# A change to a kernel

A Trainium2 kernel in raw Bass. Each change is traced through the code before it is run; then its result is given, and at the end why.

## The inputs

The reference program's inputs, by name, type and shape:

~~~text
x: float32 [8, 128, 256]
ctx_2048: float32 [8, 128, 256]
L0_xattn_ssm_kernel: float32 [16, 256]
L0_xattn_D: float32 [16]
L0_ffn_wq_gate: int32 [704, 256]
L0_ffn_s_gate: float32 [704]
L0_ffn_wq_up: int32 [704, 256]
L0_ffn_s_up: float32 [704]
L0_ffn_wq_down: int32 [256, 704]
L0_ffn_s_down: float32 [256]
~~~

## The kernel

This version passes the check below. Parts that the changes do not touch are left out, as marked.

~~~python
from contextlib import ExitStack
import concourse.bass as bass
from concourse import mybir
F32 = mybir.dt.float32
F32R = mybir.dt.float32r
F16 = mybir.dt.float16
I32 = mybir.dt.int32
ALU = mybir.AluOpType
ACT = mybir.ActivationFunctionType
P = 128
B, H, C, L = 8, 16, 8, 256
HID = 704
ZERO_POINT = 128.0
EPS = 1e-5
HALVES = L // P
EXT = C + C // 2
PAIRS = C * (C // 2) + C // 2
COLS = B * PAIRS
TILE_HEADS = P // (B * C)
BLOCK_HEADS = 2 * TILE_HEADS
TILES = H // TILE_HEADS
BLOCKS = H // BLOCK_HEADS
ROWS = 2 * P
CHUNKS = -(-HID // P)
CHANNEL = B * TILE_HEADS
SPARE = 3 * CHANNEL
BACK = 4 * P + SPARE
CROSS = BACK + 3 * (P + SPARE)
TERMS = CROSS + P
SLOT_AT = [0, P, 2 * P, 3 * P, BACK, BACK + P + SPARE, BACK + 2 * (P + SPARE), CROSS]
def view(ap, offset, dims):
    return bass.AP(ap.tensor, ap.offset + offset, [list(ap.ap[0])] + [list(d) for d in dims])
def chunk_size(t):
    return min(P, HID - t * P)
def build(nc, x, ctx_ext, taps, skip, wg_t, s_gate, wu_t, s_up, wd_t, s_down, taps_pad, out):
    with ExitStack() as ctx:
        def sb(name, shape, dt=F32):
            return ctx.enter_context(nc.sbuf_tensor(name, shape, dt))
        def sem(name):
            return ctx.enter_context(nc.semaphore(name))
        x_sb = sb("x_sb", [P, TILES, L])
        k_ext = sb("k_ext", [P, H, HALVES, EXT * B])
        products = sb("products", [P, H, HALVES * COLS])
        toeplitz = sb("toeplitz", [P, BLOCK_HEADS, L])
        taps_sb = sb("taps_sb", [H, P + L])
        skip_all = sb("skip_all", [P, H])
        anti = sb("anti", [P, P])
        skip_sb = sb("skip_sb", [H, 1])
        ident = sb("ident", [P, P])
        q_rows = sb("q_rows", [P, 2, L])
        q_ext = sb("q_ext", [P, 2, TILE_HEADS * HALVES * EXT * B])
        terms = sb("terms", [P, 2, HALVES * TERMS])
        ident16 = sb("ident16", [P, P], F16)
        f_rows = sb("f_rows", [P, 2, L])
        f_row_parts = sb("f_row_parts", [P, 2, 2, L], F16)
        f_parts = sb("f_parts", [P, 2, HALVES, ROWS], F16)
# ... lines 57 to 65 left out
        wg_int = sb("wg_int", [P, HALVES, HID], I32)
        wu_int = sb("wu_int", [P, HALVES, HID], I32)
        wd_int = sb("wd_int", [P, CHUNKS, L], I32)
        wg = sb("wg", [P, HALVES, HID], F16)
        wu = sb("wu", [P, HALVES, HID], F16)
        wd = sb("wd", [P, CHUNKS, L], F32R)
        sg_sb = sb("sg_sb", [P, CHUNKS])
        su_sb = sb("su_sb", [P, CHUNKS])
        sd_sb = sb("sd_sb", [P, L])
# ... lines 75 to 79 left out
        BANK = 512
        conv = [ctx.enter_context(nc.psum_tensor(f"conv{n}", [P, 2 * BANK], F32)) for n in range(2)]
        HALF0 = BANK - COLS
        turn = ctx.enter_context(nc.psum_tensor("turn", [P, BANK], F32))
        turn16 = turn[:, :].bitcast(F16).rearrange("p (n c l) -> p n c l", n=4, c=HALVES)[:, 0:2]
        gate_up = [ctx.enter_context(nc.psum_tensor(f"gate_up{n}", [P, 2, ROWS], F32)) for n in range(2)]
        down = ctx.enter_context(nc.psum_tensor("down", [P, 2, L], F32))
        taps_loaded = sem("taps_loaded")
        taps_ready = sem("taps_ready")
        taps_stored = sem("taps_stored")
        windows_loaded = [sem("window0_loaded"), sem("windows_loaded")]
        skip_loaded = sem("skip_loaded")
        windows_ready = sem("windows_ready")
        toeplitz_loaded = [sem(f"toeplitz_loaded{s}") for s in range(BLOCK_HEADS)]
        x0_loaded, x_loaded = sem("x0_loaded"), sem("x_loaded")
        k_loaded = [sem("k_head0_loaded"), sem("k_block0_loaded"), sem("k_loaded")]
        w_loaded = sem("w_loaded")
        w_ready = sem("w_ready")
        ident_zeroed, ident_ready, anti_ready = sem("ident_zeroed"), sem("ident_ready"), sem("anti_ready")
        first_made = sem("first_made")
        made = sem("made")
        conv_done = sem("conv_done")
# ... lines 102 to 105 left out
        q_rstd = sem("q_rstd")
        q_normed = sem("q_normed")
        q_turned = sem("q_turned")
        q_ready = sem("q_ready")
        terms_ready = sem("terms_ready")
        summed = sem("summed")
        x1_steps = sem("x1_steps")
# ... lines 113 to 115 left out
        f_turned = sem("f_turned")
        f_ready = sem("f_ready")
# ... lines 118 to 128 left out
        def wait(eng, semaphore, per_block, block, offset):
            credit = 1 if semaphore in credited else 0
            if not isinstance(block, int) or per_block * block + offset > 0:
                eng.wait_ge(semaphore, block * per_block + (offset + credit))
        def wait_place(eng, semaphore, per_block, block, offset):
            wait(eng, semaphore, per_block, block, offset if isinstance(block, int) else max(offset, 0))
        def multiply_pairs(eng, n, done):
            k = k_ext[:, bass.ds(n, 1)]
            o = products[:, bass.ds(n, 1)]
            eng.tensor_tensor(
                view(o, 0, [[COLS, HALVES], [C * B, 4], [1, C * B]]),
                view(k, 0, [[EXT * B, HALVES], [0, 4], [1, C * B]]),
                view(k, 0, [[EXT * B, HALVES], [B, 4], [1, C * B]]), ALU.mult)
            eng.tensor_tensor(
                view(o, 4 * C * B, [[COLS, HALVES], [1, 4 * B]]),
                view(k, 0, [[EXT * B, HALVES], [1, 4 * B]]),
                view(k, 4 * B, [[EXT * B, HALVES], [1, 4 * B]]), ALU.mult).then_inc(done, 1)
        def subtract_high(eng, i, t):
            m = chunk_size(t)
            wait(eng, h_hi_ready, CHUNKS, i, t + 1)
            wait_place(eng, chunk_down, CHUNKS, i, t + 1 - CHUNKS)
            eng.tensor_tensor(h_lo[0:m, t, :], hidden[0:m, t, :], h_hi[0:m, t, :],
                              ALU.subtract).then_inc(h_lo_ready, 1)
        def add_ffn(eng, i, r):
            x1 = x_sb[:, bass.ds(i * 2 + r, 1), :]
            wait(eng, out_scaled, 2, i, r + 1)
            eng.tensor_tensor(x1, x1, ffn_out[:, r:r + 1, :], ALU.add).then_inc(out_ready, 1)
# ... lines 156 to 162 left out
        def _(sp):
            def load_toeplitz(i, s):
                src = bass.AP(taps_pad.tensor, (i * BLOCK_HEADS + s) * (P + L) + 1, [[1, P], [1, L]])
                sp.dma_start(toeplitz[:, s, :], src).then_inc(toeplitz_loaded[s], 16)
            def store(i, r):
                wait(sp, out_ready, 2, i, r + 1)
                sp.dma_start(out_at(i, r), x_at(i, r)).then_inc(out_stored, 16)
            def out_at(i, r):
                return out[bass.ds((i * 2 + r) * P, P), :]
            def x_at(i, r):
                return x_sb[:, bass.ds(i * 2 + r, 1), :]
            sp.dma_start(k_ext[:, 0:1], ctx_ext[:, 0:1]).then_inc(k_loaded[0], 16)
            sp.dma_start(skip_all[:, :], skip.rearrange("h a -> (h a)").partition_broadcast(P)).then_inc(skip_loaded, 16)
            sp.dma_start(k_ext[:, 1:BLOCK_HEADS], ctx_ext[:, 1:BLOCK_HEADS]).then_inc(k_loaded[1], 16)
            sp.dma_start(toeplitz[:, 1:, :],
                         bass.AP(taps.tensor, P + L + 1, [[1, P], [P + L, BLOCK_HEADS - 1], [1, L]]))\
                .then_inc(windows_loaded[1], 16)
            sp.dma_start(taps_sb[:, :], taps).then_inc(taps_loaded, 16)
            sp.dma_start(skip_sb[:, :], skip).then_inc(taps_loaded, 16)
            sp.dma_start(k_ext[:, BLOCK_HEADS:], ctx_ext[:, BLOCK_HEADS:]).then_inc(k_loaded[2], 16)
            sp.dma_start(x_sb[:, 2:TILES, :], x[ROWS:, :].rearrange("(t p) l -> p t l", p=P)).then_inc(x_loaded, 16)
            sp.wait_ge(taps_ready, 1)
            sp.dma_start(taps_pad, taps_sb[:, :]).then_inc(taps_stored, 16)
            full = (CHUNKS - 1) * P
            sp.dma_start(wg_int[:, :, :], wg_t.rearrange("(c p) n -> p c n", p=P)).then_inc(w_loaded, 16)
            sp.dma_start(wu_int[:, :, :], wu_t.rearrange("(c p) n -> p c n", p=P)).then_inc(w_loaded, 16)
            sp.dma_start(wd_int[:, 0:CHUNKS - 1, :],
                         wd_t[0:full, :].rearrange("(t p) n -> p t n", p=P)).then_inc(w_loaded, 16)
            sp.dma_start(wd_int[0:HID - full, CHUNKS - 1, :], wd_t[full:HID, :]).then_inc(w_loaded, 16)
            sp.dma_start(sg_sb[:, :], s_gate).then_inc(w_loaded, 16)
            sp.dma_start(su_sb[:, :], s_up).then_inc(w_loaded, 16)
            sp.dma_start(sd_sb[:, :], s_down.partition_broadcast(P)).then_inc(w_loaded, 16)
            def reload(i):
                for s in range(BLOCK_HEADS):
                    wait(sp, conv_done, BLOCK_HEADS, i, s + 1)
                    load_toeplitz(i + 1, s)
            sp.wait_ge(taps_stored, 16)
            reload(0)
            with sp.Fori(1, BLOCKS - 1) as i:
                reload(i)
                store(i - 1, 0)
                store(i - 1, 1)
            for i in range(BLOCKS - 2, BLOCKS):
                store(i, 0)
                store(i, 1)
            sp.wait_ge(out_stored, 16 * TILES)
        @block.gpsimd
        def _(pool):
# ... lines 211 to 219 left out
            nc.gpsimd.affine_select(out=ident[:, :], in_=ident[:, :], compare_op=ALU.not_equal, fill=1.0,
                                    base=0, pattern=[[-1, P]], channel_multiplier=1).then_inc(ident_ready, 1)
            pool.wait_ge(ident_ready, 1)
            nc.gpsimd.tensor_copy(ident16[:, :], ident[:, :]).then_inc(ident_ready, 1)
            def root(base, power, result, done):
                nc.gpsimd.tensor_tensor(result, base, power, ALU.pow).then_inc(done, 1)
            def root_q(tiles, count):
                pool.wait_ge(q_variance, count)
                root(variance_q[:, tiles], minus_half[:, tiles], rstd_q[:, tiles], q_rstd)
            def root_f(i, r):
                wait(pool, x1_steps, 8, i, 4 * r + 4)
                wait(pool, f_normed, 2, i, r - 1)
                root(variance_f[:, r:r + 1], minus_half[:, 0:1], rstd_f[:, r:r + 1], f_rstd)
            def step(i, ffn, current, following):
                n = BLOCK_HEADS * i + BLOCK_HEADS
                if following:
                    multiply_pairs(nc.gpsimd, n, made)
                if ffn:
                    subtract_high(nc.gpsimd, i - 1, 0)
                    subtract_high(nc.gpsimd, i - 1, 1)
                if following:
                    multiply_pairs(nc.gpsimd, n + 1, made)
                if ffn:
                    subtract_high(nc.gpsimd, i - 1, 2)
                    subtract_high(nc.gpsimd, i - 1, 3)
                    subtract_high(nc.gpsimd, i - 1, 4)
                if following:
                    multiply_pairs(nc.gpsimd, n + 2, made)
                if isinstance(i, int) and i == 0:
                    root_q(slice(2, TILES), 2)
                if current:
                    root_f(i, 0)
                if ffn:
                    subtract_high(nc.gpsimd, i - 1, 5)
                if following:
                    multiply_pairs(nc.gpsimd, n + 3, made)
                if current:
                    root_f(i, 1)
                if ffn:
                    add_ffn(nc.gpsimd, i - 1, 0)
                    add_ffn(nc.gpsimd, i - 1, 1)
            root_q(slice(0, 2), 1)
            pool.wait_ge(k_loaded[1], 16)
            multiply_pairs(nc.gpsimd, 2, made)
            multiply_pairs(nc.gpsimd, 3, made)
            pool.wait_ge(k_loaded[2], 16)
            step(0, False, True, True)
            with pool.Fori(1, BLOCKS - 1) as i:
                step(i, True, True, True)
            step(BLOCKS - 1, True, True, False)
        @block.scalar
        def _(act):
            def evict_q(i, r):
                wait(act, q_turned, 2, i, r + 1)
                wait(act, terms_ready, BLOCK_HEADS, i, 2 * r + 2 - BLOCK_HEADS)
                o, src = q_ext[:, r, :], turn[:, :]
                half, head = EXT * B, HALVES * EXT * B
                nc.scalar.activation(
                    view(o, 0, [[head, TILE_HEADS], [half, HALVES], [1, C * B]]),
                    view(src, 0, [[1, TILE_HEADS], [P, HALVES], [TILE_HEADS, C * B]]), ACT.Copy)
                nc.scalar.activation(
                    view(o, C * B, [[head, TILE_HEADS], [half, HALVES], [1, 4 * B]]),
                    view(src, 0, [[1, TILE_HEADS], [P, HALVES], [TILE_HEADS, 4 * B]]),
                    ACT.Copy).then_inc(q_ready, 1)
            def evict_f(i, r):
                wait(act, f_turned, 2, i, r + 1)
                nc.scalar.activation(f_parts[:, :, :, r * P:(r + 1) * P], turn16, ACT.Copy).then_inc(f_ready, 1)
            def gate(i, t):
                m = chunk_size(t)
                wait(act, gate_up_done, CHUNKS, i, t + 1)
                wait_place(act, hidden_ready, CHUNKS, i, t + 1 - CHUNKS)
                nc.scalar.activation(gate_act[0:m, t, :], gate_up_of(i, t)[0:m, 0, :], ACT.Silu,
                                     scale=sg_sb[0:m, t:t + 1]).then_inc(gate_act_ready, 1)
            def hidden_high(i, t):
                m = chunk_size(t)
                wait(act, hidden_ready, CHUNKS, i, t + 1)
                wait_place(act, chunk_down, CHUNKS, i, t + 1 - CHUNKS)
                nc.scalar.activation(h_hi[0:m, t, :], hidden[0:m, t, :], ACT.Copy).then_inc(h_hi_ready, 1)
            def convert_weights():
                act.wait_ge(w_loaded, 7 * 16)
                nc.scalar.activation(wg[:, :, :], wg_int[:, :, :], ACT.Copy, bias=-ZERO_POINT)
                nc.scalar.activation(wu[:, :, :], wu_int[:, :, :], ACT.Copy, bias=-ZERO_POINT)
                nc.scalar.activation(wd[:, 0:CHUNKS - 1, :], wd_int[:, 0:CHUNKS - 1, :], ACT.Copy, bias=-ZERO_POINT)
                m = chunk_size(CHUNKS - 1)
                nc.scalar.activation(wd[0:m, CHUNKS - 1, :], wd_int[0:m, CHUNKS - 1, :], ACT.Copy,
                                     bias=-ZERO_POINT).then_inc(w_ready, 1)
            def step(i, ffn, current, following):
                if ffn:
                    gate(i - 1, 0)
                if current:
                    evict_q(i, 1)
                if ffn:
                    gate(i - 1, 1)
                    hidden_high(i - 1, 0)
                    hidden_high(i - 1, 1)
                    for t in range(2, CHUNKS):
                        gate(i - 1, t)
                        hidden_high(i - 1, t)
                if following:
                    evict_q(i + 1, 0)
                if current:
                    evict_f(i, 0)
                    evict_f(i, 1)
            act.dma_start(toeplitz[:, 0, :], bass.AP(taps.tensor, 1, [[1, P], [1, L]])).then_inc(windows_loaded[0], 16)
            act.dma_start(x_sb[:, 0:2, :], x[0:ROWS, :].rearrange("(t p) l -> p t l", p=P)).then_inc(x0_loaded, 16)
            nc.scalar.preload_act_table(ACT.Silu)
            evict_q(0, 0)
            evict_q(0, 1)
            convert_weights()
            evict_q(1, 0)
            evict_f(0, 0)
            evict_f(0, 1)
            with act.Fori(1, BLOCKS - 1) as i:
                step(i, True, True, True)
            step(BLOCKS - 1, True, True, False)
            step(BLOCKS, True, False, False)
        @block.vector
        def _(dve):
            def first_window(s):
                dve.scalar_tensor_tensor(out=toeplitz[:, s, 0:P], in0=anti[:, :], scalar=skip_all[:, s:s + 1],
                                         in1=toeplitz[:, s, 0:P], op0=ALU.mult, op1=ALU.add).then_inc(windows_ready, 1)
            def tile_of(i, r):
                return x_sb[:, bass.ds(i * 2 + r, 1), :].rearrange("p t l -> p (t l)")
            def variances_q(tiles, count):
                for t in tiles:
                    last = dve.bn_stats(stats_q[:, t, :], x_sb[:, t, :])
                last.then_inc(q_stats, 1)
                dve.wait_ge(q_stats, count)
                for t in tiles:
                    last = dve.bn_aggr(moments_q[:, t, :], stats_q[:, t, :])
                last.then_inc(q_moments, 1)
                dve.wait_ge(q_moments, count)
                dve.tensor_scalar(variance_q[:, tiles[0]:tiles[-1] + 1],
                                  view(moments_q[:, tiles[0], :], 1, [[2, len(tiles)]]), EPS, None,
                                  ALU.add).then_inc(q_variance, 1)
            def norm_q(i, r):
                tile = bass.ds(i * 2 + r, 1)
                wait(dve, q_turned, 2, i, r - 1)
                dve.tensor_scalar(q_rows[:, r, :], tile_of(i, r),
                                  moments_q[:, tile, 0:1].rearrange("p t c -> p (t c)"), rstd_q[:, tile],
                                  ALU.subtract, ALU.mult).then_inc(q_normed, 1)
# ... lines 361 to 363 left out
            def add_attention(i, r):
                x1 = tile_of(i, r)
                wait(dve, summed, 2, i, r + 1)
                dve.tensor_tensor(x1, x1, turn[:, 0:L], ALU.add).then_inc(x1_steps, 1)
                wait_apart(x1_steps, 8, i, 4 * r + 1)
                dve.bn_stats(stats_f[:, r, :], x1).then_inc(x1_steps, 1)
                wait_apart(x1_steps, 8, i, 4 * r + 2)
                dve.bn_aggr(moments_f[:, r, :], stats_f[:, r, :]).then_inc(x1_steps, 1)
                wait(dve, x1_steps, 8, i, 4 * r + 3)
                dve.tensor_scalar(variance_f[:, r:r + 1], moments_f[:, r, 1:2], EPS, None,
                                  ALU.add).then_inc(x1_steps, 1)
            def norm_f(i, r):
                wait(dve, f_rstd, 2, i, r + 1)
                dve.tensor_scalar(f_rows[:, r, :], tile_of(i, r), moments_f[:, r, 0:1], rstd_f[:, r:r + 1],
                                  ALU.subtract, ALU.mult).then_inc(f_steps, 1)
                wait(dve, f_steps, 4, i, 2 * r + 1)
                wait(dve, f_turned, 2, i, r - 1)
                dve.tensor_copy(f_row_parts[:, r, 0, :], f_rows[:, r, :]).then_inc(f_steps, 1)
                wait(dve, f_steps, 4, i, 2 * r + 2)
                dve.tensor_tensor(f_row_parts[:, r, 1, :], f_rows[:, r, :], f_row_parts[:, r, 0, :],
                                  ALU.subtract).then_inc(f_normed, 1)
# ... lines 385 to 411 left out
            def hidden_units(i, t):
                m = chunk_size(t)
                wait(dve, gate_act_ready, CHUNKS, i, t + 1)
                wait_place(dve, h_lo_ready, CHUNKS, i, t + 1 - CHUNKS)
                dve.scalar_tensor_tensor(out=hidden[0:m, t, :], in0=gate_up_of(i, t)[0:m, 1, :],
                                         scalar=su_sb[0:m, t:t + 1], in1=gate_act[0:m, t, :],
                                         op0=ALU.mult, op1=ALU.mult).then_inc(hidden_ready, 1)
            def scale_out(i):
                wait(dve, chunk_down, CHUNKS, i, CHUNKS)
                for r in range(2):
                    wait_place(dve, out_ready, 2, i, r - 1)
                    dve.tensor_tensor(ffn_out[:, r, :], down[:, r, :], sd_sb[:, :],
                                      ALU.mult).then_inc(out_scaled, 1)
            def step(i, ffn, current, following):
                if ffn:
                    hidden_units(i - 1, 0)
                    hidden_units(i - 1, 1)
                if current:
                    multiply_terms(i, 2)
                if ffn:
                    hidden_units(i - 1, 2)
                    hidden_units(i - 1, 3)
                    hidden_units(i - 1, 4)
                if current:
                    multiply_terms(i, 3)
                if isinstance(i, int) and i == 0:
                    dve.wait_ge(x_loaded, 16)
                    variances_q(range(2, TILES), 2)
                if current:
                    add_attention(i, 0)
                if ffn:
                    hidden_units(i - 1, 5)
                if isinstance(i, int) and i == 0:
                    dve.wait_ge(q_rstd, 2)
                if following:
                    norm_q(i + 1, 0)
                if current:
                    norm_f(i, 0)
                if following:
                    norm_q(i + 1, 1)
                if current:
                    add_attention(i, 1)
                    norm_f(i, 1)
                if following:
                    multiply_terms(i + 1, 0)
                    multiply_terms(i + 1, 1)
                if ffn:
                    scale_out(i - 1)
            def last_ffn(i):
                hidden_units(i, 0)
                for t in range(1, CHUNKS):
                    hidden_units(i, t)
                    subtract_high(dve, i, t - 1)
                subtract_high(dve, i, CHUNKS - 1)
                scale_out(i)
                for r in range(2):
                    add_ffn(dve, i, r)
            dve.wait_ge(k_loaded[0], 16)
            multiply_pairs(dve, 0, first_made)
            dve.wait_ge(windows_loaded[0], 16)
# ... lines 472 to 475 left out
            variances_q(range(0, 2), 1)
            dve.wait_ge(k_loaded[1], 16)
            multiply_pairs(dve, 1, first_made)
            dve.wait_ge(windows_loaded[1], 16)
            first_window(1)
            dve.wait_ge(q_rstd, 1)
            norm_q(0, 0)
            norm_q(0, 1)
            first_window(2)
            first_window(3)
            multiply_terms(0, 0)
            dve.wait_ge(taps_loaded, 32)
            dve.tensor_tensor(taps_sb[:, P:P + 1], taps_sb[:, P:P + 1], skip_sb[:, :], ALU.add).then_inc(taps_ready, 1)
            multiply_terms(0, 1)
            step(0, False, True, True)
            with dve.Fori(1, BLOCKS - 1) as i:
                step(i, True, True, True)
            step(BLOCKS - 1, True, True, False)
            last_ffn(BLOCKS - 1)
        @block.tensor
        def _(pe):
            def turn_q(i, r):
                wait(pe, q_normed, 2, i, r + 1)
                if r == 0:
                    wait(pe, x1_steps, 8, i, -3)
                elif isinstance(i, int) and i == 0:
                    wait(pe, q_ready, 2, i, 1)
                else:
                    wait(pe, f_ready, 2, i, 0)
                for c in range(HALVES):
                    last = nc.tensor.transpose(turn[:, c * P:(c + 1) * P], q_rows[:, r, c * P:(c + 1) * P],
                                               ident[:, :])
                last.then_inc(q_turned, 1)
            def turn_f(i, r, following):
                wait(pe, f_normed, 2, i, r + 1)
                if r == 1:
                    wait(pe, f_ready, 2, i, 1)
                elif following:
                    wait(pe, q_ready, 2, i, 3)
                else:
                    wait(pe, x1_steps, 8, i, 5)
                for part in range(2):
                    for c in range(HALVES):
                        last = nc.tensor.transpose(turn16[:, part, c, :],
                                                   f_row_parts[:, r, part, c * P:(c + 1) * P], ident16[:, :])
                last.then_inc(f_turned, 1)
            def convolve(i, s):
                if isinstance(i, int) and i == 0:
                    if s < 2:
                        pe.wait_ge(first_made, s + 1)
                    else:
                        pe.wait_ge(made, s - 1)
                    pe.wait_ge(windows_ready, s + 1)
                else:
                    wait(pe, made, BLOCK_HEADS, i, s - 1)
                    wait(pe, toeplitz_loaded[s], 16, i, 0)
                wait(pe, terms_ready, BLOCK_HEADS, i, s - 1)
                y = conv[s % 2]
                halves = [products[:, bass.ds(i * BLOCK_HEADS + s, 1), c * COLS:(c + 1) * COLS]
                          .rearrange("p h n -> p (h n)") for c in range(HALVES)]
                within, across = toeplitz[:, s, 0:P], toeplitz[:, s, P:L]
                nc.tensor.matmul(y[:, HALF0:BANK], within, halves[0], start=True, stop=True)
                nc.tensor.matmul(y[:, BANK:BANK + COLS], within, halves[1], start=True, stop=False)
                nc.tensor.matmul(y[:, BANK:BANK + COLS], across, halves[0], start=False,
                                 stop=True).then_inc(conv_done, 1)
            def sum_terms(i, r):
                wait(pe, terms_ready, BLOCK_HEADS, i, 2 * r + 2)
                if r == 0:
                    wait(pe, q_ready, 2, i, 2)
                else:
                    wait(pe, x1_steps, 8, i, 1)
                z = terms[:, r, :]
                for c in range(HALVES):
# ... lines 549 to 566 left out
            def downs(i, t):
                m = chunk_size(t)
                wait(pe, h_lo_ready, CHUNKS, i, t + 1)
                if t == 0:
                    wait_place(pe, out_scaled, 2, i, 0)
                for r in range(2):
                    for part in (h_hi, h_lo):
                        last = nc.tensor.matmul(down[:, r, :], part[0:m, t, r * P:(r + 1) * P], wd[0:m, t, :],
                                                start=(t == 0 and r == 0 and part is h_hi),
                                                stop=(t == CHUNKS - 1 and part is h_lo), skip_group_check=True)
                last.then_inc(chunk_down, 1)
            def step(i, ffn, current, following):
                if ffn:
                    gates(i - 1, 0)
                if current:
                    turn_q(i, 1)
                if ffn:
                    gates(i - 1, 1)
                if current:
                    convolve(i, 2)
                if ffn:
                    gates(i - 1, 2)
                    downs(i - 1, 0)
                    gates(i - 1, 3)
                    downs(i - 1, 1)
                    gates(i - 1, 4)
                if current:
                    convolve(i, 3)
                if ffn:
                    downs(i - 1, 2)
                if current:
                    sum_terms(i, 0)
                if ffn:
                    gates(i - 1, 5)
                if following and not ffn:
                    convolve(i + 1, 0)
                if current:
                    sum_terms(i, 1)
                if following and ffn:
                    convolve(i + 1, 0)
                if following:
                    turn_q(i + 1, 0)
                    convolve(i + 1, 1)
                if ffn:
                    downs(i - 1, 3)
                if current:
                    turn_f(i, 0, following)
                if ffn:
                    downs(i - 1, 4)
                if current:
                    turn_f(i, 1, following)
                if ffn:
                    downs(i - 1, 5)
            def last_ffn(i):
                for t in range(4):
                    gates(i, t)
                for t in range(4, CHUNKS):
                    downs(i, t - 4)
                    gates(i, t)
                for t in range(CHUNKS - 4, CHUNKS):
                    downs(i, t)
            convolve(0, 0)
            pe.wait_ge(ident_ready, 2)
            turn_q(0, 0)
            convolve(0, 1)
            step(0, False, True, True)
            pe.wait_ge(w_ready, 1)
            with pe.Fori(1, BLOCKS - 1) as i:
                step(i, True, True, True)
            step(BLOCKS - 1, True, True, False)
            last_ffn(BLOCKS - 1)
def kernel(x, ctx_2048, L0_xattn_ssm_kernel, L0_xattn_D, L0_ffn_wq_gate, L0_ffn_s_gate, L0_ffn_wq_up,
           L0_ffn_s_up, L0_ffn_wq_down, L0_ffn_s_down):
# ... lines 640 to 645 left out
    taps = np.zeros((H, P + L), np.asarray(L0_xattn_ssm_kernel).dtype)
# ... lines 647 to 665 left out
    args = [nc.dram_tensor(name, a.shape, mybir.dt.from_np(a.dtype), kind="ExternalInput").ap()
            for name, a in arrays.items()]
    taps_pad = nc.dram_tensor("taps_pad", (H, P + L), F32).ap()
    out = nc.dram_tensor("out", (H * B * C, L), F32, kind="ExternalOutput").ap()
# ... lines 670 to 673 left out
~~~

## The check

Each version is built for the chip and then run in the instruction-level simulator with its race detector on. The run must end, and the outputs must be finite and agree with the reference within bounds. A version can fail by a data race, a semaphore race, a deadlock, NaN or inf, wrong values, a read of memory that it has not written, or a refusal by the build. The simulator fills memory that was never written with NaN and refuses most reads of bytes that still belong to an earlier tile.

## Change 1, to the kernel above

~~~diff
--- before.py
+++ after.py
@@ -22,6 +22,7 @@
 BLOCKS = H // BLOCK_HEADS
 ROWS = 2 * P
 CHUNKS = -(-HID // P)
+WARM_UP = 20
 CHANNEL = B * TILE_HEADS
 SPARE = 3 * CHANNEL
 BACK = 4 * P + SPARE
@@ -41,12 +42,14 @@
         x_sb = sb("x_sb", [P, TILES, L])
         k_ext = sb("k_ext", [P, H, HALVES, EXT * B])
         products = sb("products", [P, H, HALVES * COLS])
+        windows = sb("windows", [P, BLOCK_HEADS, L])
         toeplitz = sb("toeplitz", [P, BLOCK_HEADS, L])
         taps_sb = sb("taps_sb", [H, P + L])
         skip_all = sb("skip_all", [P, H])
         anti = sb("anti", [P, P])
         skip_sb = sb("skip_sb", [H, 1])
         ident = sb("ident", [P, P])
+        zeros = sb("zeros", [P, 2 * P], F16)
         q_rows = sb("q_rows", [P, 2, L])
         q_ext = sb("q_ext", [P, 2, TILE_HEADS * HALVES * EXT * B])
         terms = sb("terms", [P, 2, HALVES * TERMS])
@@ -92,9 +95,10 @@
         windows_ready = sem("windows_ready")
         toeplitz_loaded = [sem(f"toeplitz_loaded{s}") for s in range(BLOCK_HEADS)]
         x0_loaded, x_loaded = sem("x0_loaded"), sem("x_loaded")
-        k_loaded = [sem("k_head0_loaded"), sem("k_block0_loaded"), sem("k_loaded")]
-        w_loaded = sem("w_loaded")
+        k_loaded = [sem("k_head0_loaded"), sem("k_block0_loaded"), sem("k_block1_loaded"), sem("k_loaded")]
+        w_loaded = [sem("wg_loaded"), sem("wu_loaded"), sem("wd_loaded")]
         w_ready = sem("w_ready")
+        zeros_ready = sem("zeros_ready")
         ident_zeroed, ident_ready, anti_ready = sem("ident_zeroed"), sem("ident_ready"), sem("anti_ready")
         first_made = sem("first_made")
         made = sem("made")
@@ -174,30 +178,34 @@
             sp.dma_start(k_ext[:, 0:1], ctx_ext[:, 0:1]).then_inc(k_loaded[0], 16)
             sp.dma_start(skip_all[:, :], skip.rearrange("h a -> (h a)").partition_broadcast(P)).then_inc(skip_loaded, 16)
             sp.dma_start(k_ext[:, 1:BLOCK_HEADS], ctx_ext[:, 1:BLOCK_HEADS]).then_inc(k_loaded[1], 16)
-            sp.dma_start(toeplitz[:, 1:, :],
+            sp.dma_start(windows[:, 1:, :],
                          bass.AP(taps.tensor, P + L + 1, [[1, P], [P + L, BLOCK_HEADS - 1], [1, L]]))\
                 .then_inc(windows_loaded[1], 16)
             sp.dma_start(taps_sb[:, :], taps).then_inc(taps_loaded, 16)
             sp.dma_start(skip_sb[:, :], skip).then_inc(taps_loaded, 16)
-            sp.dma_start(k_ext[:, BLOCK_HEADS:], ctx_ext[:, BLOCK_HEADS:]).then_inc(k_loaded[2], 16)
+            heads = slice(BLOCK_HEADS, 2 * BLOCK_HEADS)
+            sp.dma_start(k_ext[:, heads], ctx_ext[:, heads]).then_inc(k_loaded[2], 16)
             sp.dma_start(x_sb[:, 2:TILES, :], x[ROWS:, :].rearrange("(t p) l -> p t l", p=P)).then_inc(x_loaded, 16)
             sp.wait_ge(taps_ready, 1)
             sp.dma_start(taps_pad, taps_sb[:, :]).then_inc(taps_stored, 16)
+            sp.wait_ge(taps_stored, 16)
+            for s in range(BLOCK_HEADS):
+                load_toeplitz(1, s)
+            sp.dma_start(wg_int[:, :, :], wg_t.rearrange("(c p) n -> p c n", p=P)).then_inc(w_loaded[0], 16)
+            sp.dma_start(wu_int[:, :, :], wu_t.rearrange("(c p) n -> p c n", p=P)).then_inc(w_loaded[1], 16)
+            heads = slice(2 * BLOCK_HEADS, H)
+            sp.dma_start(k_ext[:, heads], ctx_ext[:, heads]).then_inc(k_loaded[3], 16)
             full = (CHUNKS - 1) * P
-            sp.dma_start(wg_int[:, :, :], wg_t.rearrange("(c p) n -> p c n", p=P)).then_inc(w_loaded, 16)
-            sp.dma_start(wu_int[:, :, :], wu_t.rearrange("(c p) n -> p c n", p=P)).then_inc(w_loaded, 16)
             sp.dma_start(wd_int[:, 0:CHUNKS - 1, :],
-                         wd_t[0:full, :].rearrange("(t p) n -> p t n", p=P)).then_inc(w_loaded, 16)
-            sp.dma_start(wd_int[0:HID - full, CHUNKS - 1, :], wd_t[full:HID, :]).then_inc(w_loaded, 16)
-            sp.dma_start(sg_sb[:, :], s_gate).then_inc(w_loaded, 16)
-            sp.dma_start(su_sb[:, :], s_up).then_inc(w_loaded, 16)
-            sp.dma_start(sd_sb[:, :], s_down.partition_broadcast(P)).then_inc(w_loaded, 16)
+                         wd_t[0:full, :].rearrange("(t p) n -> p t n", p=P)).then_inc(w_loaded[2], 16)
+            sp.dma_start(wd_int[0:HID - full, CHUNKS - 1, :], wd_t[full:HID, :]).then_inc(w_loaded[2], 16)
+            sp.dma_start(sg_sb[:, :], s_gate).then_inc(w_loaded[2], 16)
+            sp.dma_start(su_sb[:, :], s_up).then_inc(w_loaded[2], 16)
+            sp.dma_start(sd_sb[:, :], s_down.partition_broadcast(P)).then_inc(w_loaded[2], 16)
             def reload(i):
                 for s in range(BLOCK_HEADS):
                     wait(sp, conv_done, BLOCK_HEADS, i, s + 1)
                     load_toeplitz(i + 1, s)
-            sp.wait_ge(taps_stored, 16)
-            reload(0)
             with sp.Fori(1, BLOCKS - 1) as i:
                 reload(i)
                 store(i - 1, 0)
@@ -232,30 +240,32 @@
                 root(variance_f[:, r:r + 1], minus_half[:, 0:1], rstd_f[:, r:r + 1], f_rstd)
             def step(i, ffn, current, following):
                 n = BLOCK_HEADS * i + BLOCK_HEADS
+                if ffn:
+                    subtract_high(nc.gpsimd, i - 1, 0)
                 if following:
                     multiply_pairs(nc.gpsimd, n, made)
                 if ffn:
-                    subtract_high(nc.gpsimd, i - 1, 0)
                     subtract_high(nc.gpsimd, i - 1, 1)
                 if following:
                     multiply_pairs(nc.gpsimd, n + 1, made)
+                if isinstance(i, int) and i == 0:
+                    root_q(slice(2, TILES), 2)
                 if ffn:
                     subtract_high(nc.gpsimd, i - 1, 2)
-                    subtract_high(nc.gpsimd, i - 1, 3)
-                    subtract_high(nc.gpsimd, i - 1, 4)
-                if following:
-                    multiply_pairs(nc.gpsimd, n + 2, made)
-                if isinstance(i, int) and i == 0:
-                    root_q(slice(2, TILES), 2)
                 if current:
                     root_f(i, 0)
                 if ffn:
-                    subtract_high(nc.gpsimd, i - 1, 5)
+                    subtract_high(nc.gpsimd, i - 1, 3)
                 if following:
-                    multiply_pairs(nc.gpsimd, n + 3, made)
+                    multiply_pairs(nc.gpsimd, n + 2, made)
                 if current:
                     root_f(i, 1)
                 if ffn:
+                    subtract_high(nc.gpsimd, i - 1, 4)
+                if following:
+                    multiply_pairs(nc.gpsimd, n + 3, made)
+                if ffn:
+                    subtract_high(nc.gpsimd, i - 1, 5)
                     add_ffn(nc.gpsimd, i - 1, 0)
                     add_ffn(nc.gpsimd, i - 1, 1)
             root_q(slice(0, 2), 1)
@@ -264,6 +274,7 @@
             multiply_pairs(nc.gpsimd, 3, made)
             pool.wait_ge(k_loaded[2], 16)
             step(0, False, True, True)
+            pool.wait_ge(k_loaded[3], 16)
             with pool.Fori(1, BLOCKS - 1) as i:
                 step(i, True, True, True)
             step(BLOCKS - 1, True, True, False)
@@ -295,49 +306,59 @@
                 wait(act, hidden_ready, CHUNKS, i, t + 1)
                 wait_place(act, chunk_down, CHUNKS, i, t + 1 - CHUNKS)
                 nc.scalar.activation(h_hi[0:m, t, :], hidden[0:m, t, :], ACT.Copy).then_inc(h_hi_ready, 1)
-            def convert_weights():
-                act.wait_ge(w_loaded, 7 * 16)
-                nc.scalar.activation(wg[:, :, :], wg_int[:, :, :], ACT.Copy, bias=-ZERO_POINT)
-                nc.scalar.activation(wu[:, :, :], wu_int[:, :, :], ACT.Copy, bias=-ZERO_POINT)
-                nc.scalar.activation(wd[:, 0:CHUNKS - 1, :], wd_int[:, 0:CHUNKS - 1, :], ACT.Copy, bias=-ZERO_POINT)
+            def convert(weights, integers):
+                return nc.scalar.activation(weights, integers, ACT.Copy, bias=-ZERO_POINT)
+            def convert_gate_up():
+                act.wait_ge(w_loaded[0], 16)
+                convert(wg[:, :, :], wg_int[:, :, :])
+                act.wait_ge(w_loaded[1], 16)
+                convert(wu[:, :, :], wu_int[:, :, :]).then_inc(w_ready, 1)
+            def convert_down():
+                act.wait_ge(w_loaded[2], 5 * 16)
+                convert(wd[:, 0:CHUNKS - 1, :], wd_int[:, 0:CHUNKS - 1, :])
                 m = chunk_size(CHUNKS - 1)
-                nc.scalar.activation(wd[0:m, CHUNKS - 1, :], wd_int[0:m, CHUNKS - 1, :], ACT.Copy,
-                                     bias=-ZERO_POINT).then_inc(w_ready, 1)
-            def step(i, ffn, current, following):
-                if ffn:
-                    gate(i - 1, 0)
+                convert(wd[0:m, CHUNKS - 1, :], wd_int[0:m, CHUNKS - 1, :]).then_inc(w_ready, 1)
+            def step(i, current, following):
+                gate(i - 1, 0)
                 if current:
                     evict_q(i, 1)
-                if ffn:
-                    gate(i - 1, 1)
-                    hidden_high(i - 1, 0)
-                    hidden_high(i - 1, 1)
-                    for t in range(2, CHUNKS):
-                        gate(i - 1, t)
-                        hidden_high(i - 1, t)
+                gate(i - 1, 1)
+                hidden_high(i - 1, 0)
+                gate(i - 1, 2)
+                hidden_high(i - 1, 1)
+                gate(i - 1, 3)
+                hidden_high(i - 1, 2)
+                gate(i - 1, 4)
+                hidden_high(i - 1, 3)
+                if current:
+                    evict_f(i, 0)
+                gate(i - 1, 5)
+                hidden_high(i - 1, 4)
+                if current:
+                    evict_f(i, 1)
                 if following:
                     evict_q(i + 1, 0)
-                if current:
-                    evict_f(i, 0)
-                    evict_f(i, 1)
-            act.dma_start(toeplitz[:, 0, :], bass.AP(taps.tensor, 1, [[1, P], [1, L]])).then_inc(windows_loaded[0], 16)
+                hidden_high(i - 1, 5)
+            act.dma_start(windows[:, 0, :], bass.AP(taps.tensor, 1, [[1, P], [1, L]])).then_inc(windows_loaded[0], 16)
             act.dma_start(x_sb[:, 0:2, :], x[0:ROWS, :].rearrange("(t p) l -> p t l", p=P)).then_inc(x0_loaded, 16)
             nc.scalar.preload_act_table(ACT.Silu)
             evict_q(0, 0)
             evict_q(0, 1)
-            convert_weights()
-            evict_q(1, 0)
+            convert_gate_up()
             evict_f(0, 0)
             evict_f(0, 1)
+            evict_q(1, 0)
+            convert_down()
             with act.Fori(1, BLOCKS - 1) as i:
-                step(i, True, True, True)
-            step(BLOCKS - 1, True, True, False)
-            step(BLOCKS, True, False, False)
+                step(i, True, True)
+            step(BLOCKS - 1, True, False)
+            step(BLOCKS, False, False)
         @block.vector
         def _(dve):
+            dve.memset(zeros[:, :], 0.0).then_inc(zeros_ready, 1)
             def first_window(s):
-                dve.scalar_tensor_tensor(out=toeplitz[:, s, 0:P], in0=anti[:, :], scalar=skip_all[:, s:s + 1],
-                                         in1=toeplitz[:, s, 0:P], op0=ALU.mult, op1=ALU.add).then_inc(windows_ready, 1)
+                dve.scalar_tensor_tensor(out=windows[:, s, 0:P], in0=anti[:, :], scalar=skip_all[:, s:s + 1],
+                                         in1=windows[:, s, 0:P], op0=ALU.mult, op1=ALU.add).then_inc(windows_ready, 1)
             def tile_of(i, r):
                 return x_sb[:, bass.ds(i * 2 + r, 1), :].rearrange("p t l -> p (t l)")
             def variances_q(tiles, count):
@@ -422,41 +443,51 @@
                     wait_place(dve, out_ready, 2, i, r - 1)
                     dve.tensor_tensor(ffn_out[:, r, :], down[:, r, :], sd_sb[:, :],
                                       ALU.mult).then_inc(out_scaled, 1)
-            def step(i, ffn, current, following):
-                if ffn:
-                    hidden_units(i - 1, 0)
-                    hidden_units(i - 1, 1)
-                if current:
-                    multiply_terms(i, 2)
-                if ffn:
-                    hidden_units(i - 1, 2)
-                    hidden_units(i - 1, 3)
-                    hidden_units(i - 1, 4)
-                if current:
-                    multiply_terms(i, 3)
-                if isinstance(i, int) and i == 0:
-                    dve.wait_ge(x_loaded, 16)
-                    variances_q(range(2, TILES), 2)
-                if current:
-                    add_attention(i, 0)
-                if ffn:
-                    hidden_units(i - 1, 5)
-                if isinstance(i, int) and i == 0:
-                    dve.wait_ge(q_rstd, 2)
-                if following:
-                    norm_q(i + 1, 0)
-                if current:
-                    norm_f(i, 0)
-                if following:
-                    norm_q(i + 1, 1)
-                if current:
-                    add_attention(i, 1)
-                    norm_f(i, 1)
-                if following:
-                    multiply_terms(i + 1, 0)
-                    multiply_terms(i + 1, 1)
-                if ffn:
-                    scale_out(i - 1)
+            def first_step():
+                multiply_terms(0, 2)
+                dve.wait_ge(x_loaded, 16)
+                variances_q(range(2, TILES), 2)
+                add_attention(0, 0)
+                multiply_terms(0, 3)
+                dve.wait_ge(q_rstd, 2)
+                norm_q(1, 0)
+                norm_f(0, 0)
+                add_attention(0, 1)
+                norm_q(1, 1)
+                norm_f(0, 1)
+                multiply_terms(1, 0)
+                multiply_terms(1, 1)
+            def step(i):
+                hidden_units(i - 1, 0)
+                multiply_terms(i, 2)
+                hidden_units(i - 1, 1)
+                multiply_terms(i, 3)
+                hidden_units(i - 1, 2)
+                add_attention(i, 0)
+                hidden_units(i - 1, 3)
+                norm_q(i + 1, 0)
+                norm_f(i, 0)
+                add_attention(i, 1)
+                hidden_units(i - 1, 4)
+                norm_q(i + 1, 1)
+                norm_f(i, 1)
+                hidden_units(i - 1, 5)
+                multiply_terms(i + 1, 0)
+                multiply_terms(i + 1, 1)
+                scale_out(i - 1)
+            def last_step(i):
+                multiply_terms(i, 2)
+                hidden_units(i - 1, 0)
+                multiply_terms(i, 3)
+                add_attention(i, 0)
+                hidden_units(i - 1, 1)
+                norm_f(i, 0)
+                add_attention(i, 1)
+                hidden_units(i - 1, 2)
+                norm_f(i, 1)
+                for t in range(3, CHUNKS):
+                    hidden_units(i - 1, t)
+                scale_out(i - 1)
             def last_ffn(i):
                 hidden_units(i, 0)
                 for t in range(1, CHUNKS):
@@ -483,37 +514,33 @@
             norm_q(0, 1)
             first_window(2)
             first_window(3)
-            multiply_terms(0, 0)
             dve.wait_ge(taps_loaded, 32)
             dve.tensor_tensor(taps_sb[:, P:P + 1], taps_sb[:, P:P + 1], skip_sb[:, :], ALU.add).then_inc(taps_ready, 1)
+            multiply_terms(0, 0)
             multiply_terms(0, 1)
-            step(0, False, True, True)
+            first_step()
             with dve.Fori(1, BLOCKS - 1) as i:
-                step(i, True, True, True)
-            step(BLOCKS - 1, True, True, False)
+                step(i)
+            last_step(BLOCKS - 1)
             last_ffn(BLOCKS - 1)
         @block.tensor
         def _(pe):
             def turn_q(i, r):
                 wait(pe, q_normed, 2, i, r + 1)
                 if r == 0:
-                    wait(pe, x1_steps, 8, i, -3)
-                elif isinstance(i, int) and i == 0:
+                    wait(pe, f_ready, 2, i, 0)
+                else:
                     wait(pe, q_ready, 2, i, 1)
-                else:
-                    wait(pe, f_ready, 2, i, 0)
                 for c in range(HALVES):
                     last = nc.tensor.transpose(turn[:, c * P:(c + 1) * P], q_rows[:, r, c * P:(c + 1) * P],
                                                ident[:, :])
                 last.then_inc(q_turned, 1)
-            def turn_f(i, r, following):
+            def turn_f(i, r):
                 wait(pe, f_normed, 2, i, r + 1)
-                if r == 1:
+                if r == 0:
+                    wait(pe, x1_steps, 8, i, 5)
+                else:
                     wait(pe, f_ready, 2, i, 1)
-                elif following:
-                    wait(pe, q_ready, 2, i, 3)
-                else:
-                    wait(pe, x1_steps, 8, i, 5)
                 for part in range(2):
                     for c in range(HALVES):
                         last = nc.tensor.transpose(turn16[:, part, c, :],
@@ -533,7 +560,8 @@
                 y = conv[s % 2]
                 halves = [products[:, bass.ds(i * BLOCK_HEADS + s, 1), c * COLS:(c + 1) * COLS]
                           .rearrange("p h n -> p (h n)") for c in range(HALVES)]
-                within, across = toeplitz[:, s, 0:P], toeplitz[:, s, P:L]
+                matrix = windows if isinstance(i, int) and i == 0 else toeplitz
+                within, across = matrix[:, s, 0:P], matrix[:, s, P:L]
                 nc.tensor.matmul(y[:, HALF0:BANK], within, halves[0], start=True, stop=True)
                 nc.tensor.matmul(y[:, BANK:BANK + COLS], within, halves[1], start=True, stop=False)
                 nc.tensor.matmul(y[:, BANK:BANK + COLS], across, halves[0], start=False,
@@ -568,6 +596,7 @@
                 m = chunk_size(t)
                 wait(pe, h_lo_ready, CHUNKS, i, t + 1)
                 if t == 0:
+                    pe.wait_ge(w_ready, 2)
                     wait_place(pe, out_scaled, 2, i, 0)
                 for r in range(2):
                     for part in (h_hi, h_lo):
@@ -575,65 +604,79 @@
                                                 start=(t == 0 and r == 0 and part is h_hi),
                                                 stop=(t == CHUNKS - 1 and part is h_lo), skip_group_check=True)
                 last.then_inc(chunk_down, 1)
-            def step(i, ffn, current, following):
-                if ffn:
-                    gates(i - 1, 0)
-                if current:
-                    turn_q(i, 1)
-                if ffn:
-                    gates(i - 1, 1)
-                if current:
-                    convolve(i, 2)
-                if ffn:
-                    gates(i - 1, 2)
-                    downs(i - 1, 0)
-                    gates(i - 1, 3)
-                    downs(i - 1, 1)
-                    gates(i - 1, 4)
-                if current:
-                    convolve(i, 3)
-                if ffn:
-                    downs(i - 1, 2)
-                if current:
-                    sum_terms(i, 0)
-                if ffn:
-                    gates(i - 1, 5)
-                if following and not ffn:
-                    convolve(i + 1, 0)
-                if current:
-                    sum_terms(i, 1)
-                if following and ffn:
-                    convolve(i + 1, 0)
-                if following:
-                    turn_q(i + 1, 0)
-                    convolve(i + 1, 1)
-                if ffn:
-                    downs(i - 1, 3)
-                if current:
-                    turn_f(i, 0, following)
-                if ffn:
-                    downs(i - 1, 4)
-                if current:
-                    turn_f(i, 1, following)
-                if ffn:
-                    downs(i - 1, 5)
+            def warm_up():
+                pe.wait_ge(zeros_ready, 1)
+                for n in range(WARM_UP):
+                    nc.tensor.matmul(turn[:, 0:2 * P], zeros[:, 0:P], zeros[:, :], start=True, stop=True)
+            def first_step():
+                convolve(0, 0)
+                pe.wait_ge(ident_ready, 2)
+                turn_q(0, 0)
+                convolve(0, 1)
+                turn_q(0, 1)
+                convolve(0, 2)
+                sum_terms(0, 0)
+                convolve(0, 3)
+                convolve(1, 0)
+                sum_terms(0, 1)
+                convolve(1, 1)
+                turn_f(0, 0)
+                turn_f(0, 1)
+                turn_q(1, 0)
+            def step(i):
+                turn_q(i, 1)
+                gates(i - 1, 0)
+                convolve(i, 2)
+                gates(i - 1, 1)
+                convolve(i, 3)
+                gates(i - 1, 2)
+                downs(i - 1, 0)
+                sum_terms(i, 0)
+                gates(i - 1, 3)
+                downs(i - 1, 1)
+                sum_terms(i, 1)
+                gates(i - 1, 4)
+                downs(i - 1, 2)
+                convolve(i + 1, 0)
+                turn_f(i, 0)
+                gates(i - 1, 5)
+                downs(i - 1, 3)
+                turn_f(i, 1)
+                turn_q(i + 1, 0)
+                convolve(i + 1, 1)
+                downs(i - 1, 4)
+                downs(i - 1, 5)
+            def last_step(i):
+                turn_q(i, 1)
+                convolve(i, 2)
+                gates(i - 1, 0)
+                convolve(i, 3)
+                sum_terms(i, 0)
+                gates(i - 1, 1)
+                sum_terms(i, 1)
+                gates(i - 1, 2)
+                downs(i - 1, 0)
+                gates(i - 1, 3)
+                downs(i - 1, 1)
+                gates(i - 1, 4)
+                downs(i - 1, 2)
+                turn_f(i, 0)
+                gates(i - 1, 5)
+                downs(i - 1, 3)
+                turn_f(i, 1)
+                downs(i - 1, 4)
+                downs(i - 1, 5)
             def last_ffn(i):
-                for t in range(4):
+                for t in range(CHUNKS):
                     gates(i, t)
-                for t in range(4, CHUNKS):
-                    downs(i, t - 4)
-                    gates(i, t)
-                for t in range(CHUNKS - 4, CHUNKS):
+                for t in range(CHUNKS):
                     downs(i, t)
-            convolve(0, 0)
-            pe.wait_ge(ident_ready, 2)
-            turn_q(0, 0)
-            convolve(0, 1)
-            step(0, False, True, True)
+            warm_up()
+            first_step()
             pe.wait_ge(w_ready, 1)
             with pe.Fori(1, BLOCKS - 1) as i:
-                step(i, True, True, True)
-            step(BLOCKS - 1, True, True, False)
+                step(i)
+            last_step(BLOCKS - 1)
             last_ffn(BLOCKS - 1)
 def kernel(x, ctx_2048, L0_xattn_ssm_kernel, L0_xattn_D, L0_ffn_wq_gate, L0_ffn_s_gate, L0_ffn_wq_up,
            L0_ffn_s_up, L0_ffn_wq_down, L0_ffn_s_down):
~~~

### Trace

**Step 1. The diff, in order.**
- `WARM_UP = 20`; new SBUF tensors `windows` (like `toeplitz`) and `zeros` (fp16, 256 wide).
- Semaphores: `k_loaded` has four entries, `w_loaded` three, and `zeros_ready` is new.
- SP: block 0 windows go to `windows`; `load_toeplitz(1, s)` is issued without `conv_done`; the k and weight loads are split; `reload(0)` is gone.
- GpSimd: `subtract_high`, `root_q` and `root_f` move; a wait on `k_loaded[3]` precedes the loop.
- ScalarE: conversion is split in two; `evict_f(i, 0)` now precedes `gate(i - 1, 5)`, and `evict_q(i + 1, 0)` follows `evict_f(i, 1)`.
- VectorE: memset of `zeros`; `first_window` works on `windows`; separate first, middle and last steps.
- TensorE: new waits in `turn_q` and `turn_f`; `convolve` picks `windows` for block 0; `downs` waits `w_ready` 2; warm-up matmuls; new orders; `last_ffn` runs all gates before all downs.

**Step 2. Sizes and new names.** TILE_HEADS = 2, BLOCK_HEADS = 4, TILES = 8, BLOCKS = 4, COLS = 288 and CHUNKS = 6. `windows` adds 4*256*4 = 4096 bytes per partition and `zeros` adds 512. The largest printed tensors are `products` at 36864 and `terms` at 19456; the printed sum is near 130 KB, so this growth is small against the usable SBUF. The warm-up matmul takes fp16 operands of 128 by 128 and 128 by 256 and writes 256 fp32 columns, inside one bank. `zeros` is written whole before `zeros_ready` reaches 1.

**Step 3. Do block 0 windows have a writer before each read?** `act.dma_start(windows[:, 0, :]` and `sp.dma_start(windows[:, 1:, :]` fill all four. VectorE visibly waits `windows_loaded[1]` before `first_window(1)`; lines 472-475 are left out. `convolve(0, s)` waits `windows_ready, s + 1`, which follows both the load and the addition for s = 1 to 3.

**Step 4. Can the early Toeplitz load hit a reader?** `convolve(0, s)` now reads only `windows`, so `toeplitz` is untouched before the first load. Block 1 waits 16 on `toeplitz_loaded[s]`. `reload(1)` waits `conv_done` 4+s+1 before loading block 2, so the old matrix has been consumed. Block 2 waits 32 and block 3 waits 48. One DMA per semaphore is in flight at a time.

**Step 5. Key and weight loads.** GpSimd's step 0 makes heads 4 to 7; `k_loaded[2]` covers exactly these. The wait on `k_loaded[3]` precedes heads 8 to 15. `w_loaded[2]` receives five DMAs and the wait is 80, the full total. TensorE waits `w_ready` 1 before gates and 2 before the first down; ScalarE posts 1 after `wu` and 2 after `wd`.

**Step 6. The `turn` bank in the prologue.** TensorE writes warm-up, then `turn_q(0, 0)`. `turn_q(0, 1)` waits `q_ready` 1 and `sum_terms(0, 0)` waits `q_ready` 2. `sum_terms(0, 1)` waits `x1_steps` 1, `turn_f(0, 0)` waits `x1_steps` 5, `turn_f(0, 1)` waits `f_ready` 1, and `turn_q(1, 0)` waits `f_ready` 2. Each writer waits for the preceding reader. At i = 2 the same chain gives q_ready 5, q_ready 6, x1_steps 17, x1_steps 21, f_ready 5 and f_ready 6. Whatever constant credit is used is added to the wait; its list is left out.

**Step 7. Does the first trip, i = 1, lock up?** `made` is 6 after GpSimd's step 0, enough for `convolve(1, 2)` at 5 and `convolve(1, 3)` at 6. `convolve(2, 0)` needs 7, made after `subtract_high(0, 0)`. `root_f(1, 0)` follows `subtract_high(0, 2)`, which needs `hidden_high(0, 2)`, which needs only `gate(0, 3)` ahead of it; TensorE reaches `gates(0, 3)` before `sum_terms(1, 1)`. `turn_f(1, 0)` then needs `norm_f(1, 0)`, which VectorE reaches before `hidden_units(0, 4)`. `evict_f(1, 0)` needs that turn and `gate(0, 5)` comes after it, in the order TensorE has too. No cycle shows in the printed waits. In `last_ffn`, `hidden`, `h_hi` and `h_lo` have one place per chunk, so six gates may precede the downs.

**Step 8. Who still reads `f_parts` when `evict_f(i, 0)` writes it?** The tensor is `sb("f_parts", [P, 2, HALVES, ROWS], F16)`: part, half and row, with no block index. `evict_f(i, r)` writes `f_parts[:, :, :, r * P:(r + 1) * P]` for every block, so block 1 overwrites block 0's rows. The body of `gates` is left out. The printed surroundings leave little room, though: the normalised, transposed rows exist only in `f_parts`, and `gate_up` is `[P, 2, ROWS]`, 256 rows for each chunk. Every `gates(i - 1, t)`, t = 0 to 5, therefore consumes block i-1's rows, the r = 0 half included.

**Step 9. What kept the write behind these reads?** Previously ScalarE ran `gate(i - 1, t)` for all t up to 5 before `evict_f(i, 0)`, and `gate` has `wait(act, gate_up_done, CHUNKS, i, t + 1)`. Thus all six gates were complete. TensorE also issued `gates(i - 1, 5)` before `turn_f(i, 0, following)`. Both protections have moved.

**Step 10. Follow i = 1 in the new code.** TensorE:
`turn_f(i, 0)`
`gates(i - 1, 5)`
ScalarE, after `gate(0, 4)` and `hidden_high(0, 3)`:
`evict_f(i, 0)`
`gate(i - 1, 5)`
The eviction waits only `f_turned` 2*1+0+1 = 3 (plus any constant credit), posted by `turn_f(1, 0)`, which precedes `gates(0, 5)`. ScalarE has seen `gate_up_done` only through chunk 4. Hence ScalarE may write rows 0 to 127 of block 1 into `f_parts` while, or before, TensorE streams the same bytes for chunk 5 of block 0. A wait inside `gates` cannot repair this: holding the matmul until after the write would give it block 1's rows, and a wait for earlier events leaves the pair unordered. `evict_f` is printed whole and has no wait on `gates(0, 5)`. The engines are unsynchronized and run their own streams, as the Trainium skill's architecture page states.

**Step 11. The other half and later trips.** `turn_f(1, 1)` follows `gates(0, 5)` on TensorE, and `gate(0, 5)` precedes `evict_f(1, 1)`, so the r = 1 half is ordered. Trip i = 2 and `last_step(3)` repeat the r = 0 fault with blocks 1 and 2. The GpSimd moves change only the pace; each `subtract_high` keeps `h_hi_ready` and `chunk_down`.

**Step 12. Weighing.** The prologue, loads, `turn` chain and printed credits hold. The one fault is the write after read on the single `f_parts`, first met in trip i = 1 and present on every schedule as an unordered pair. Wrong finite values for chunk 5 would be its consequence in a run without detection. With the race detector on, a data race is expected to be reported first. The remaining doubt is the unseen body of `gates`.

Verdict before the run: it fails with a data race (chance of passing: 4 in 100).

### Result

The version failed with a data race.

~~~text
RaceCondition: Single-core race (core 0)
WRITE(f_parts) without proper synchronization with prior op READ(f_parts) which is PE instruction #188, but this WRITE is only synchronized with PE instructions through #183.
Prior Instruction I-1422 :  PE Matmult out=[dt.float32@gate_up1_set+256:[[512, 64], [1, 256]]] in=[dt.float16@f_parts_set:[[1024, 128], [1, 256]], dt.float16@wu_set+640:[[1408, 128], [1, 64]]] start_tensor_calc=True stop_tensor_calc=False tile_size=(128, 64) tile_position=(0, 0) 
Current Instruction I-532 : ACT Activation wait:S[f_turned]>=R[Activation_tmp_529] out=[dt.float16@f_parts_set:[[1024, 128], [256, 4], [1, 128]]] in=[dt.float16@turn_set:[[1024, 128], [1, 512]], 0, 1, 0] func=ActivationFunctionType.Copy  update:S[f_ready]++1
~~~

## Trying a fix

Step 10 found it: the ACT write of `f_parts` (I-532) is synchronized with PE through #183, not #188, the `wu` read I-1422. `gate(i - 1, 5)` must precede `evict_f(i, 0)`. Separately, `last_step` puts `hidden_units` 2 and 3 behind `norm_f` calls whose roots GpSimd issues after `subtract_high` 2 and 3.

~~~diff
--- before.py
+++ after.py
@@ -331,7 +331,7 @@
                 gate(i - 1, 4)
                 hidden_high(i - 1, 3)
+                gate(i - 1, 5)
                 if current:
                     evict_f(i, 0)
-                gate(i - 1, 5)
                 hidden_high(i - 1, 4)
                 if current:
@@ -482,9 +482,10 @@
                 add_attention(i, 0)
                 hidden_units(i - 1, 1)
+                hidden_units(i - 1, 2)
                 norm_f(i, 0)
                 add_attention(i, 1)
-                hidden_units(i - 1, 2)
+                hidden_units(i - 1, 3)
                 norm_f(i, 1)
-                for t in range(3, CHUNKS):
+                for t in range(4, CHUNKS):
                     hidden_units(i - 1, t)
                 scale_out(i - 1)
~~~

The `gate_up_done` wait for chunk 5 now stands before the eviction. TensorE issues `gates(i - 1, 5)` without needing that eviction, so no cycle arises. In the last step, hidden chunks 2 and 3 now precede the `norm_f` calls that need their roots, which removes a deadlock the race hid. TensorE reaches gates 2 to 4 before `turn_f(i, 0)`. The remaining risk is the left-out waits in `gates`, `multiply_terms` and `wait_apart`. Chance of passing: 84 in 100.

The patched version passed the check.

The pass confirms that the race is gone with TensorE's order kept. It does not show the deadlock in `last_step`: no run met it and neither hunk was tried alone, though the printed waits close that cycle. "TensorE issues `gates(i - 1, 5)` without needing that eviction" guessed at a left-out body. The patch cures the fault and gives up the overlap of `evict_f(i, 0)` with the chunk 5 gates; it was not run on a chip.

## Why change 1 failed

The deciding rule, from the message, is that a write must be synchronized with the earlier read. In the kernel before the change, `gate(i - 1, 5)` ahead of `evict_f(i, 0)` supplied this, and so did `gates(i - 1, 5)` ahead of `turn_f(i, 0, following)`. Putting `gate(i - 1, 5)` back ahead of `evict_f(i, 0)` orders this pair with TensorE's new order kept; the VectorE hunk has no part in it. A chip is exposed too: the Trainium skill's architecture page calls unsynchronized access to the same memory a real hazard.

The trace in hindsight. The verdict was right, by the right cause for the race. Steps 8 to 10 decided it.

Step 7 is false in "which needs only `gate(0, 3)` ahead of it": `hidden_high(0, 2)` also waits `hidden_ready` 3 (plus any constant credit), and `evict_q(1, 1)` and `hidden_high(0, 1)` stand ahead of it. No cycle follows in that trip.

Step 7's "No cycle shows in the printed waits" fails in `last_step(3)`. `norm_f(3, 0)` waits for `root_f(3, 0)`, which GpSimd issues after `subtract_high(2, 2)`. That needs `hidden_units(2, 2)`, which VectorE issues after `norm_f(3, 0)`. `norm_f(3, 1)` and chunk 3 close the same kind of cycle. So step 12's "The one fault" is false as well. Both subtractions stood ahead of those roots before the change too, so these cycles come from VectorE's new `last_step`.

Step 11's "The GpSimd moves change only the pace" is false for another reason. VectorE's new `step` issues `hidden_units(i - 1, 4)` after `norm_f(i, 0)`. Had GpSimd kept `subtract_high(i - 1, 4)` ahead of `root_f(i, 0)`, that would close a cycle in the loop as well, so the moves decide whether the loop can run. All of this rests on the printed code; no run reported it.

Step 8 inferred the reads inside the left-out `gates`; the message confirms 256 rows of `f_parts` read for chunk 5. Step 7's one place per chunk for `hidden`, `h_hi` and `h_lo` rested on left-out declarations. The patched version leaves `last_ffn`, the `windows` split and the warm-up alone, so its pass settles those doubts, for the simulator only.

To carry over. When evictions and matmuls are reordered around a single-buffered operand, find the last matmul reading the old block and check that a semaphore wait on the overwriting engine, at or before the overwriting instruction, covers it, not merely the transposes that produce the new data. Repeat the deadlock walk for each separately written step, the last one included.
